# A change to a kernel

A Trainium2 kernel in Tile for eight cores. Each change is traced through the code before it is run; then its result is given, and at the end why.

## The inputs

From the reference program:

~~~python
kernel_name = 'mk_seq_preln_d1_jaxref_r4_2655cb'
~~~

The reference program's inputs, by name, type and shape, before any split over the cores:

~~~text
L0_attn_x: bfloat16 [8, 1024, 256]
L0_attn_W_dt: bfloat16 [256, 256]
L0_attn_b_dt: bfloat16 [256]
L0_attn_W_B: bfloat16 [8, 256]
L0_attn_W_C: bfloat16 [8, 256]
L0_attn_A_log: bfloat16 [256, 8]
L0_attn_D_param: bfloat16 [256]
L0_ffn_gate_w: bfloat16 [15, 256]
L0_ffn_fc1_w: bfloat16 [15, 512, 256]
L0_ffn_fc1_b: bfloat16 [15, 512]
L0_ffn_geglu_mult: bfloat16 [15, 256]
L0_ffn_fc2_w: bfloat16 [15, 256, 256]
L0_ffn_fc2_b: bfloat16 [15, 256]
L0_ffn_s_fc1_w: bfloat16 [1024, 256]
L0_ffn_s_fc1_b: bfloat16 [1024]
L0_ffn_s_geglu_mult: bfloat16 [512]
L0_ffn_s_fc2_w: bfloat16 [256, 512]
L0_ffn_s_fc2_b: bfloat16 [256]
~~~

## The kernel

This version passes the check below. Parts that the changes do not touch are left out, as marked.

~~~python
import concourse.tile as tile
from concourse import mybir
from concourse import bass
from concourse.masks import make_identity, make_upper_triangular
from contextlib import ExitStack
AF = mybir.ActivationFunctionType
OP = mybir.AluOpType
F32 = mybir.dt.float32
BF = mybir.dt.bfloat16
AX = mybir.AxisListType
L, D, N, E, F, FS = 1024, 256, 8, 15, 256, 512
NT = L // 128
CH = [(0, 256), (256, 256), (512, 256), (768, 128), (896, 128)]
LD = [(0, 256), (256, 256), (512, 256), (768, 256)]
GRP = [0, 0, 1]
UN = [(0, 2), (2, 2), (4, 3), (7, 1)]
CAP = [160, 128]
GTOK = [512, 384]
NCH = len(CH)
HMAX = 20.0
THR = 0.99 * HMAX * HMAX
def input_shard_spec():
    return {"L0_attn_x": (("core_a", "core_b", "hbm"), None, None)}
def kernel(tc, ins, outs):
    nc = tc.nc
    out = outs[0]
    ins = {k: (v[:, :, :] if len(v.shape) == 3 else v[:, :] if len(v.shape) == 2 else v[:]) for k, v in ins.items()}
    x = ins["L0_attn_x"]
    with ExitStack() as es:
        cp = es.enter_context(tc.sbuf_pool(name="const", bufs=1))
        sm = es.enter_context(tc.sbuf_pool(name="small", bufs=4))
        rt = es.enter_context(tc.sbuf_pool(name="route", bufs=2))
        ps = es.enter_context(tc.psum_pool(name="psmm", bufs=4))
        pa = es.enter_context(tc.psum_pool(name="psacc", bufs=1))
        p2 = es.enter_context(tc.psum_pool(name="pssm", bufs=2))
        dr = es.enter_context(tc.tile_pool(name="dram", bufs=1, space=bass.MemoryType.DRAM))
        pl_ = es.enter_context(tc.psum_pool(name="pstl", bufs=1))
        wks = ExitStack()
        wk = wks.enter_context(tc.sbuf_pool(name="wk", bufs=2))
        nc.scalar.preload_act_table_set("softplus")
        xs = cp.tile([128, NT, D], BF, name="xs")
# ... lines 42 to 44 left out
        wbc = cp.tile([32, D], BF, name="wbc")
        wdt = cp.tile([128, 2, D], BF, name="wdt")
        ve = cp.tile([4, 128], BF, name="ve")
        alog = cp.tile([128, 2, N], BF, name="alog")
        nc.scalar.dma_start(out=wdt[:], in_=ins["L0_attn_W_dt"].rearrange("(h p) d -> p h d", p=128))
        nc.scalar.dma_start(out=wbc[0:8, :], in_=ins["L0_attn_W_B"])
        nc.scalar.dma_start(out=wbc[8:16, :], in_=ins["L0_attn_W_C"])
        nc.scalar.dma_start(out=wbc[16:31, :], in_=ins["L0_ffn_gate_w"])
        nc.scalar.dma_start(out=ve[0:2, :], in_=ins["L0_attn_b_dt"].rearrange("(h p) -> h p", p=128))
        nc.scalar.dma_start(out=ve[2:4, :], in_=ins["L0_attn_D_param"].rearrange("(h p) -> h p", p=128))
        nc.scalar.dma_start(out=alog[:], in_=ins["L0_attn_A_log"].rearrange("(h p) n -> p h n", p=128))
        ident = cp.tile([128, 128], BF, name="ident")
        make_identity(nc, ident[:])
        tri = cp.tile([128, 128], BF, name="tri")
        make_upper_triangular(nc, tri[:], val=1.0, diag=False)
        ones = cp.tile([128, 128], BF, name="ones")
        nc.gpsimd.memset(ones[:], 1.0)
        mhalf = cp.tile([128, NT], F32, name="mhalf")
        nc.gpsimd.memset(mhalf[:], -0.5)
        c_, r_ = (0.1 + 0.001) / 2, (0.1 - 0.001) / 2
        kt = 0.5 / (r_ + 1e-8)
        cb = cp.tile([128, 1], F32, name="cb")
        nc.gpsimd.memset(cb[:], -c_ * kt)
        ioE = cp.tile([128, E], F32, name="ioE")
        for e in range(E):
            nc.gpsimd.memset(ioE[:, e:e + 1], float(e))
        fl = cp.tile([128, 12], F32, name="fl")
        nc.gpsimd.memset(fl[:], 0.0)
        fs = cp.tile([128, 5], F32, name="fs")
        fb = cp.tile([128, 16], BF, name="fb")
        nc.gpsimd.memset(fb[:], 0.0)
        fi = cp.tile([1, 1], mybir.dt.int32, name="fi")
        zt = cp.tile([128, 512], BF, name="zt")
        nc.gpsimd.memset(zt[:], 0.0)
        pwm = ps.tile([128, 512], F32, name="pwm", tag="mm")
        for i in range(14):
            nc.tensor.matmul(pwm[:], lhsT=zt[:, 0:128], rhs=zt[:], start=True, stop=True)
        mv = cp.tile([128, NT, 2], F32, name="mv")
        rstd = cp.tile([128, NT], F32, name="rstd")
        xln = rt.tile([128, NT, D], BF, name="xln", tag="xn", bufs=1)
        xlnT = cp.tile([128, 2, L], BF, name="xlnT")
        wdtT = cp.tile([128, 2, D], BF, name="wdtT")
        wbcT = cp.tile([128, 2, 32], BF, name="wbcT")
        bcT = cp.tile([16, L], BF, name="bcT")
        bcd = dr.tile([16, L], BF, name="bcd")
        cbd = dr.tile([16, L], BF, name="cbd")
        dt = cp.tile([128, 2, L], F32, name="dt")
        vf = cp.tile([128, 4], F32, name="vf")
        pt = ps.tile([128, 4], BF, name="pv", tag="mm")
        nc.tensor.transpose(pt[:], ve[:], ident[0:4, 0:4])
        nc.vector.tensor_copy(vf[:], pt[:])
        pt = ps.tile([128, 2, D], BF, name="pt", tag="mm")
        for h in range(2):
            for g in range(2):
                nc.tensor.transpose(pt[:, h, g * 128:(g + 1) * 128], wdt[:, g, h * 128:(h + 1) * 128], ident[:])
        nc.scalar.copy(wdtT[:], pt[:])
        pt = ps.tile([128, 2, 32], BF, name="pt", tag="mm")
        for h in range(2):
            nc.tensor.transpose(pt[:, h, 0:31], wbc[0:31, h * 128:(h + 1) * 128], ident[0:31, 0:31])
        nc.scalar.copy(wbcT[:, :, 0:31], pt[:, :, 0:31])
        sp = None
        for g in range(2):
            js = slice(g * 4, (g + 1) * 4)
            sl = slice(g * 512, (g + 1) * 512)
            for j in range(g * 4, (g + 1) * 4):
                st = sm.tile([128, 6], F32, name="st")
# ... lines 111 to 117 left out
            pt = ps.tile([128, 2, 512], BF, name="pt", tag="mm")
# ... lines 119 to 123 left out
            pb = pa.tile([16, 512], F32, name="pb", tag="acc")
# ... lines 125 to 128 left out
            for h in range(2):
                pz = ps.tile([128, 512], F32, name="pz", tag="mm")
# ... lines 131 to 133 left out
        As = cp.tile([128, 2, N], F32, name="As")
        Ar = cp.tile([128, 2, N], F32, name="Ar")
        dtx = cp.tile([128, 2, L], BF, name="dtx")
        with tc.issue_after(sp.ins):
            nc.scalar.activation(out=As[:], in_=alog[:], func=AF.Tanh, scale=0.5 / (5.0 + 1e-8))
            nc.scalar.activation(out=As[:], in_=As[:], func=AF.Exp, scale=10.0)
            kA = -0.5 / (8.0 + 1e-8)
            nc.vector.tensor_scalar(out=Ar[:], in0=As[:], scalar1=kA, scalar2=None, op0=OP.mult)
            for g in range(2):
                sl = slice(g * 512, (g + 1) * 512)
                nc.scalar.activation(out=dt[:, :, sl], in_=dt[:, :, sl], func=AF.Tanh, scale=kt, bias=cb[:])
                nc.vector.tensor_scalar(out=dt[:, :, sl], in0=dt[:, :, sl], scalar1=r_ / 0.5, scalar2=c_, op0=OP.mult, op1=OP.add)
                nc.vector.tensor_tensor(out=dtx[:, :, sl], in0=dt[:, :, sl], in1=xlnT[:, :, sl], op=OP.mult)
        dgD = cp.tile([128, 2, 128], BF, name="dgD")
        for h in range(2):
            nc.gpsimd.tensor_scalar(out=dgD[:, h, :], in0=ident[:], scalar1=vf[:, 2 + h:3 + h], scalar2=None, op0=OP.mult)
        def load_bc(c):
            t0, TC = LD[c]
            sl = slice(t0, t0 + TC)
            BB = wk.tile([128, N, TC], BF, name="BB")
            CC = wk.tile([128, N, TC], BF, name="CC")
            nc.sync.dma_start(out=BB[:], in_=bcd[0:8, sl].partition_broadcast(128))
            i = nc.sync.dma_start(out=CC[:], in_=bcd[8:16, sl].partition_broadcast(128))
            return BB, CC, i
        bc = [load_bc(0), load_bc(1)]
        vl = cp.tile([102, 128], BF, name="vl")
        b2 = cp.tile([16, D], BF, name="b2")
        s1T = cp.tile([128, 2, 2 * FS], BF, name="s1T")
        s2T = cp.tile([128, 4, D], BF, name="s2T")
        w1T = cp.tile([128, E, 2, 2 * F], BF, name="w1T")
        w2T = cp.tile([128, E, 2, D], BF, name="w2T")
        xsds, ysds = [], []
        for g in range(2):
            xsds.append(dr.tile([E * CAP[g] + GTOK[g], D], BF, name=f"xsd{g}"))
            ysds.append(dr.tile([E * CAP[g] + GTOK[g], D], BF, name=f"ysd{g}"))
        def zero(g):
            rows = E * CAP[g] // 120 // 2
            return nc.sync.dma_start(out=xsds[g][0:E * CAP[g], :].rearrange("(p j r) d -> p j (r d)", p=120, r=2),
                                     in_=zt[0:120].unsqueeze(1).to_broadcast([120, rows, 512]))
        with tc.issue_after(bc[1][2].ins):
            nc.sync.dma_start(out=vl[0:60, :], in_=ins["L0_ffn_fc1_b"].rearrange("e (q p) -> (e q) p", p=128))
            nc.sync.dma_start(out=vl[60:90, :], in_=ins["L0_ffn_geglu_mult"].rearrange("e (q p) -> (e q) p", p=128))
            nc.sync.dma_start(out=vl[90:98, :], in_=ins["L0_ffn_s_fc1_b"].rearrange("(q p) -> q p", p=128))
            nc.sync.dma_start(out=vl[98:102, :], in_=ins["L0_ffn_s_geglu_mult"].rearrange("(q p) -> q p", p=128))
            nc.sync.dma_start(out=b2[0:15, :], in_=ins["L0_ffn_fc2_b"])
            nc.sync.dma_start(out=b2[15:16, :], in_=ins["L0_ffn_s_fc2_b"].rearrange("(a d) -> a d", a=1))
            zl = zero(0)
            nc.sync.dma_start_transpose(out=s1T[:], in_=ins["L0_ffn_s_fc1_w"])
            nc.sync.dma_start_transpose(out=s2T[:], in_=ins["L0_ffn_s_fc2_w"])
        def weights(e0, e1):
            for e in range(e0, e1):
                nc.sync.dma_start_transpose(out=w1T[:, e], in_=ins["L0_ffn_fc1_w"][e])
                i = nc.sync.dma_start_transpose(out=w2T[:, e], in_=ins["L0_ffn_fc2_w"][e])
            return i
        with tc.issue_after(zl.ins):
            wi = weights(0, 5)
        vlf = cp.tile([128, 102], F32, name="vlf")
        ptv = ps.tile([128, 102], BF, name="ptv", tag="mm")
        nc.tensor.transpose(ptv[:], vl[:], ident[0:102, 0:102])
        nc.vector.tensor_copy(vlf[:], ptv[:])
        x2 = cp.tile([128, NT, D], F32, name="x2")
        xn = rt.tile([128, NT, D], BF, name="xn", bufs=1)
        x2nT = cp.tile([128, 2, L], BF, name="x2nT")
        hprev = [None, None]
        mv2 = cp.tile([128, NT, 2], F32, name="mv2")
        rs2 = cp.tile([128, NT], F32, name="rs2")
        das, dbs, hhs, hcs, pys = {}, {}, {}, {}, {}
        def da(c, h):
            t0, TC = LD[c]
            sl = slice(t0, t0 + TC)
            d = wk.tile([128, N * TC], F32, name="da", bufs=4)
            v = d[:].rearrange("p (s n t) -> p s n t", s=2, n=N) if c == 3 else d[:].rearrange("p (s n t) -> p s n t", s=1, n=N)
            for n in range(N):
                nc.scalar.activation(out=v[:, :, n, :], in_=dt[:, h, sl].rearrange("p (s t) -> p s t", s=v.shape[1]), func=AF.Tanh, scale=Ar[:, h, n:n + 1])
            nc.scalar.activation(out=d[:], in_=d[:], func=AF.Exp, scale=8.0 / 0.5)
            das[c, h] = v
            if c == 3:
                das[4, h] = v[:, 1:2]
        def dbx(c, h):
            t0, TC = LD[c]
            sl = slice(t0, t0 + TC)
            d = wk.tile([128, N * TC], BF, name="db")
            if c == 3:
                v = d[:].rearrange("p (s n t) -> p s n t", s=2, n=N)
                for i in range(2):
                    nc.vector.tensor_tensor(out=v[:, i], in0=bc[c][0][:, :, i * 128:(i + 1) * 128],
                                            in1=dtx[:, h, t0 + i * 128:t0 + (i + 1) * 128].unsqueeze(1).to_broadcast([128, N, 128]), op=OP.mult)
                dbs[4, h] = v[:, 1:2]
            else:
                v = d[:].rearrange("p (s n t) -> p s n t", s=1, n=N)
                nc.vector.tensor_tensor(out=v[:, 0], in0=bc[c][0][:], in1=dtx[:, h, sl].unsqueeze(1).to_broadcast([128, N, TC]), op=OP.mult)
            dbs[c, h] = v
        def scan(c, h):
            TC = CH[c][1]
            a, b = das[c, h][:, 0], dbs[c, h][:, 0]
            if c > 0:
                t8 = sm.tile([128, N], F32, name="t8")
                nc.vector.tensor_tensor(out=t8[:], in0=a[:, :, 0], in1=hprev[h][:], op=OP.mult)
                nc.vector.tensor_tensor(out=b[:, :, 0], in0=b[:, :, 0], in1=t8[:], op=OP.add)
            nc.vector.memset(a[:, :, 0:1], 0.0)
            hh = wk.tile([128, N, TC], BF, name="hh", bufs=2)
            nc.vector.tensor_tensor_scan(out=hh[:].rearrange("p n t -> p (n t)"), data0=a.rearrange("p n t -> p (n t)"),
                                         data1=b.rearrange("p n t -> p (n t)"), initial=0.0, op0=OP.mult, op1=OP.add)
            if c < NCH - 1:
                hl = sm.tile([128, N], BF, name=f"hl{h}")
                nc.vector.tensor_copy(hl[:], hh[:, :, TC - 1])
                hprev[h] = hl
            hhs[c, h] = hh
        def hcm(c, h, eng):
            TC = CH[c][1]
            CC = bc[min(c, 3)][1]
            o = 128 if c == 4 else 0
            hc = wk.tile([128, N, TC], BF, name=f"hc{h}", bufs=1)
            eng.tensor_tensor(out=hc[:], in0=hhs[c, h][:], in1=CC[:, :, o:o + TC], op=OP.mult)
            hcs[c, h] = hc
        def ymm(c, h):
            t0, TC = CH[c]
            J, j0 = TC // 128, t0 // 128
            k0 = (-t0) % 10
            nt = (TC - k0 + 9) // 10
            pgm = ps.tile([128, 32], F32, name="pgm", tag="mm")
            for n in range(N):
                v = hhs[c, h][:, n, k0::10]
                nc.tensor.matmul(pgm[0:nt, 0:nt], lhsT=v, rhs=v, start=n == 0, stop=n == N - 1)
            nc.vector.tensor_reduce(out=fl[0:nt, 2 * c + h:2 * c + h + 1], in_=pgm[0:nt, 0:nt], axis=AX.X, op=OP.max)
            if h == 0:
                pys[c] = p2.tile([128, J, D], F32, name="py", tag="sm")
            for jj in range(J):
                j = j0 + jj
                pyj[j] = pys[c][:, jj, :]
                o = pys[c][:, jj, h * 128:(h + 1) * 128]
                nc.tensor.matmul(o, lhsT=xlnT[:, h, j * 128:(j + 1) * 128], rhs=dgD[:, h, :], start=True, stop=False)
                nc.tensor.matmul(o, lhsT=ident[:], rhs=xs[:, j, h * 128:(h + 1) * 128], start=False, stop=False)
                for n in range(N):
                    nc.tensor.matmul(o, lhsT=hcs[c, h][:, n, jj * 128:(jj + 1) * 128], rhs=ident[:], start=False, stop=n == N - 1)
        def x2copy(c):
            t0, TC = CH[c]
            nc.scalar.copy(x2[:, t0 // 128:(t0 + TC) // 128, :], pys[c][:])
        pyj = {}
        plrs = {}
        def bn(u):
            j0, J = UN[u]
            for j in range(j0, j0 + J):
                st = sm.tile([128, 6], F32, name="st")
                nc.vector.bn_stats(st[:], pyj[j])
                nc.vector.bn_aggr(mv2[:, j, :], st[:])
            js = slice(j0, j0 + J)
            nc.vector.tensor_scalar(out=rs2[:, js], in0=mv2[:, js, 1], scalar1=1e-5, scalar2=None, op0=OP.add)
            nc.gpsimd.tensor_tensor(out=rs2[:, js], in0=rs2[:, js], in1=mhalf[:, js], op=OP.pow)
        def norm(u):
            j0, J = UN[u]
            t0, TC = j0 * 128, J * 128
            for j in range(j0, j0 + J):
                nc.vector.tensor_scalar(out=xn[:, j, :], in0=pyj[j], scalar1=mv2[:, j, 0:1], scalar2=rs2[:, j:j + 1], op0=OP.subtract, op1=OP.mult)
        def norm2(u):
            j0, J = UN[u]
            t0, TC = j0 * 128, J * 128
            pt = ps.tile([128, 2, TC], BF, name="pt", tag="mm")
            for jj in range(J):
                for h in range(2):
                    nc.tensor.transpose(pt[:, h, jj * 128:(jj + 1) * 128], xn[:, j0 + jj, h * 128:(h + 1) * 128], ident[:])
            (nc.scalar.copy if u == 2 else nc.vector.tensor_copy)(x2nT[:, :, t0:t0 + TC], pt[:])
            plr = ps.tile([128, 2, J + 1, 16], F32, name="plr", tag="mm")
            plrs[u] = plr
            for jj in range(J):
                j = j0 + jj
                for h in range(2):
                    nc.tensor.matmul(plr[:, 0, jj, 0:E], lhsT=x2nT[:, h, j * 128:(j + 1) * 128], rhs=wbcT[:, h, 16:31], start=h == 0, stop=h == 1)
        mkb = cp.tile([128, NT, E], BF, name="mkb")
        RT = {}
        lgA = cp.tile([128, NT, E], F32, name="lgA")
        m8A = cp.tile([128, NT, 8], F32, name="m8A")
        MA = cp.tile([128, NT, 3, E], BF, name="MA")
        def route1(c):
            j0, J = UN[c]
            dense = c == 3
            plr = plrs[c]
            js = slice(j0, j0 + J)
            lg, m8, M = lgA[:, js], m8A[:, js], MA[:, js]
            nc.vector.tensor_copy(lg, plr[:, 0, 0:J, 0:E])
            ix = rt.tile([128, J, 8], mybir.dt.uint32, name="ix")
            for jj in range(J):
                nc.vector.max(m8[:, jj, :], lg[:, jj, :])
            for jj in range(J):
                nc.vector.max_index(ix[:, jj, :], m8[:, jj, :], lg[:, jj, :])
            ixf = rt.tile([128, J, 3], F32, name="ixf")
            nc.vector.tensor_copy(ixf[:], ix[:, :, 0:3])
            sh4 = [128, J, 3, E]
            nc.vector.tensor_tensor(out=M, in0=ioE[:].unsqueeze(1).unsqueeze(1).to_broadcast(sh4),
                                    in1=ixf[:].unsqueeze(3).to_broadcast(sh4), op=OP.is_equal)
            with nc.allow_low_precision("sums of one-hot rows"):
                nc.vector.tensor_reduce(out=mkb[:, js, :], in_=M.rearrange("p j k e -> p j e k"), axis=AX.X, op=OP.add)
            RT[c] = dict(M=M)
            if not dense:
                first = UN[GRP.index(GRP[c])][0]
                for jj in range(J):
                    j = j0 + jj
                    for i in range(first, j):
                        nc.tensor.matmul(plr[:, 1, jj, 0:E], lhsT=ones[:], rhs=mkb[:, i, :], start=i == first, stop=False)
                    nc.tensor.matmul(plr[:, 1, jj, 0:E], lhsT=tri[:], rhs=mkb[:, j, :], start=j == first, stop=True)
                if c > 0:
                    for i in range(first, j0 + J):
                        nc.tensor.matmul(plr[:, 1, J, 0:E], lhsT=ones[:], rhs=mkb[:, i, :], start=i == first, stop=i == j0 + J - 1)
        def route2(c):
            j0, J = UN[c]
            g = GRP[c]
            sh4 = [128, J, 3, E]
            sh3 = [128, J, E]
            rk = rt.tile([128, J, E], F32, name="rk")
            nc.vector.scalar_tensor_tensor(out=rk[:], in0=ioE[:].unsqueeze(1).to_broadcast(sh3), scalar=float(CAP[g]), in1=plrs[c][:, 1, 0:J, 0:E], op0=OP.mult, op1=OP.add)
            t4 = rt.tile([128, J, 3, E], F32, name="t4", bufs=1)
            nc.vector.tensor_tensor(out=t4[:], in0=RT[c]["M"], in1=rk[:].unsqueeze(2).to_broadcast(sh4), op=OP.mult)
            posf = rt.tile([128, J, 3], F32, name="posf")
            nc.vector.tensor_reduce(out=posf[:], in_=t4[:], axis=AX.X, op=OP.add)
            posu = rt.tile([128, J * 3], mybir.dt.uint32, name="posu", bufs=4)
            nc.vector.tensor_copy(posu[:], posf[:].rearrange("p j k -> p (j k)"))
            RT[c]["posu"] = posu
            if c > 0:
                nc.vector.tensor_reduce(out=fl[:, 9 + c:10 + c], in_=plrs[c][:, 1, J, 0:E], axis=AX.X, op=OP.max)
        def scatter(c):
            j0, J = UN[c]
            g = GRP[c]
            for jj in range(J):
                for k in range(3):
                    i = jj * 3 + k
                    sc = nc.gpsimd.indirect_dma_start(out=xsds[g][:, :], out_offset=bass.IndirectOffsetOnAxis(ap=RT[c]["posu"][:, i:i + 1], axis=0),
                                                      in_=xn[:, j0 + jj, :], in_offset=None).ins
                    tc.declare_no_dep(sc, group=f"sc{g}", reason="the scatters write distinct rows")
                    tc.add_to_no_dep_group(f"sc{g}", sc)
                    yield
        def route3():
            J = NT
            sh4 = [128, J, 3, E]
            sh3 = [128, J, E]
            df = rt.tile([128, J, E], F32, name="df", bufs=1)
            nc.vector.tensor_tensor(out=df[:], in0=lgA[:], in1=m8A[:, :, 0:1].to_broadcast(sh3), op=OP.subtract)
            yield
            ex = rt.tile([128, J, E], F32, name="ex", bufs=1)
            nc.scalar.activation(out=df[:], in_=df[:], func=AF.Tanh, scale=0.5)
            dn = rt.tile([128, J, E], F32, name="dn", bufs=1)
            nc.vector.tensor_scalar(out=dn[:], in0=df[:], scalar1=-1.0, scalar2=1.0, op0=OP.mult, op1=OP.add)
            yield
            nc.vector.reciprocal(dn[:], dn[:])
            yield
            nc.vector.scalar_tensor_tensor(out=ex[:], in0=df[:], scalar=1.0, in1=dn[:], op0=OP.add, op1=OP.mult)
            yield
            z = rt.tile([128, J], F32, name="z", bufs=1)
            nc.vector.tensor_reduce(out=z[:], in_=ex[:], axis=AX.X, op=OP.add)
            yield
            nc.vector.tensor_tensor(out=ex[:], in0=ex[:], in1=mkb[:], op=OP.mult)
            yield
            s3 = rt.tile([128, J], F32, name="s3", bufs=1)
            nc.vector.tensor_reduce(out=s3[:], in_=ex[:], axis=AX.X, op=OP.add)
            yield
            nc.vector.scalar_tensor_tensor(out=s3[:], in0=z[:], scalar=1e-20, in1=s3[:], op0=OP.mult, op1=OP.add)
            yield
            nc.vector.reciprocal(s3[:], s3[:])
            yield
            comb = rt.tile([128, J, 16], BF, name="comb", bufs=1)
            nc.vector.memset(comb[:, :, 15:16], 1.0)
            yield
            nc.vector.tensor_tensor(out=ex[:], in0=ex[:], in1=s3[:].unsqueeze(2).to_broadcast(sh3), op=OP.mult)
            yield
            nc.vector.tensor_copy(comb[:, :, 0:E], ex[:])
            yield
            t5 = rt.tile([128, J, 3, E], BF, name="t5", bufs=1)
            nc.vector.tensor_tensor(out=t5[:], in0=MA[:], in1=comb[:, :, 0:E].unsqueeze(2).to_broadcast(sh4), op=OP.mult)
            yield
            w = rt.tile([128, J, 3], F32, name="w", bufs=1)
            nc.vector.tensor_reduce(out=w[:], in_=t5[:], axis=AX.X, op=OP.add)
            yield
            RT["w"] = w
            RT["ex"] = ex
            RT["comb"] = comb
        def route3b():
            J = NT
            comb = RT["comb"]
            cbT = rt.tile([16, L], BF, name="cbT", bufs=1)
            ptc = ps.tile([16, L], BF, name="ptc", tag="mm")
            for jj in range(J):
                nc.tensor.transpose(ptc[:, jj * 128:(jj + 1) * 128], comb[:, jj, :], ident[:])
            nc.vector.tensor_copy(cbT[:], ptc[:])
            RT["cbT"] = cbT
        def fold(e, eng):
            for q in range(2):
                m = vlf[:, 60 + 2 * e + q:61 + 2 * e + q]
                if eng is nc.scalar:
                    nc.scalar.activation(out=w2T[:, e, q, :], in_=w2T[:, e, q, :], func=AF.Copy, scale=m)
                else:
                    eng.tensor_scalar(out=w2T[:, e, q, :], in0=w2T[:, e, q, :], scalar1=m, scalar2=None, op0=OP.mult)
        def fold_s():
            for q in range(4):
                nc.vector.tensor_scalar(out=s2T[:, q, :], in0=s2T[:, q, :], scalar1=vlf[:, 98 + q:99 + q], scalar2=None, op0=OP.mult)
        def gate(a, ge, px, b, dve, xb):
            if dve:
                nc.vector.scalar_tensor_tensor(out=a, in0=px, scalar=b, in1=ge, op0=OP.add, op1=OP.mult)
            else:
                nc.scalar.activation(out=xb, in_=px, func=AF.Identity, bias=b)
        sha = {}
        def shared1(c, dve):
            t0, TC = CH[c]
            sl = slice(t0, t0 + TC)
            a = wk.tile([128, 4, TC], BF, name="as")
            sha[c] = a
            for q2 in range(2):
                pg = ps.tile([128, 2, TC], F32, name="pg", tag="mm")
                px = ps.tile([128, 2, TC], F32, name="px", tag="mm")
                for i in range(2):
                    q = q2 * 2 + i
                    for k in range(2):
                        nc.tensor.matmul(pg[:, i, :], lhsT=s1T[:, k, FS + q * 128:FS + (q + 1) * 128], rhs=x2nT[:, k, sl], start=k == 0, stop=k == 1)
                for i in range(2):
                    q = q2 * 2 + i
                    for k in range(2):
                        nc.tensor.matmul(px[:, i, :], lhsT=s1T[:, k, q * 128:(q + 1) * 128], rhs=x2nT[:, k, sl], start=k == 0, stop=k == 1)
                ge = wk.tile([128, 2, TC], BF, name="ge")
                xb = wk.tile([128, 2, TC], BF, name="xb") if not dve else ge
                for i in range(2):
                    q = q2 * 2 + i
                    nc.scalar.activation(out=ge[:, i, :], in_=pg[:, i, :], func=AF.Gelu, bias=vlf[:, 94 + q:95 + q])
                    gate(a[:, q, :], ge[:, i, :], px[:, i, :], vlf[:, 90 + q:91 + q], dve, xb[:, i, :])
                if not dve:
                    nc.gpsimd.tensor_tensor(out=a[:, q2 * 2:q2 * 2 + 2, :], in0=ge[:], in1=xb[:], op=OP.mult)
        def shared2(c):
            t0, TC = CH[c]
            J, j0 = TC // 128, t0 // 128
            a = sha[c]
            pc = p2.tile([128, J, D], F32, name="pc", tag="sm")
            for jj in range(J):
                nc.tensor.matmul(pc[:, jj, :], lhsT=RT["cbT"][:, (j0 + jj) * 128:(j0 + jj + 1) * 128], rhs=b2[:], start=True, stop=False)
                for q in range(4):
                    nc.tensor.matmul(pc[:, jj, :], lhsT=a[:, q, jj * 128:(jj + 1) * 128], rhs=s2T[:, q, :], start=False, stop=q == 3)
            js = slice(j0, j0 + J)
            nc.vector.tensor_tensor(out=x2[:, js, :], in0=pc[:], in1=x2[:, js, :], op=OP.add)
        NE = [3, 5]
        def xload(g):
            ne = NE[g]
            for e0 in range(0, E, ne):
                xT = wk.tile([128, 2, ne * CAP[g]], BF, name=f"xT{g}", tag="db" if g == 1 and e0 < 10 else "xT", bufs=2)
                nc.sync.dma_start_transpose(out=xT[:], in_=xsds[g][e0 * CAP[g]:(e0 + ne) * CAP[g], :])
                yield xT
        def experts(g, xts):
            C = CAP[g]
            ne = NE[g]
            tail = C - 128
            st = {}
            def second(e):
                a, ysb, pt2 = st.pop(e)
                i3 = e % ne
                e0 = e - i3
                py = pa.tile([128, D], F32, name="pyy", tag="acc")
                for q in range(2):
                    nc.tensor.matmul(py[:], lhsT=a[:, q, 0:128], rhs=w2T[:, e, q, :], start=q == 0, stop=q == 1)
                nc.scalar.copy(ysb[:, i3, :], py[:])
                if tail:
                    for q in range(2):
                        nc.tensor.matmul(pt2[i3 * 32:(i3 + 1) * 32, :], lhsT=a[:, q, 128:C], rhs=w2T[:, e, q, :], start=q == 0, stop=q == 1,
                                         tile_position=(0, i3 * 32))
                if i3 == ne - 1:
                    nc.sync.dma_start(out=ysds[g][e0 * C:(e0 + ne) * C, :].rearrange("(e c) d -> c e d", c=C)[0:128], in_=ysb[:])
                    if tail:
                        yst = wk.tile([96, D], BF, name="yst")
                        nc.scalar.copy(yst[:], pt2[0:96, :])
                        for i in range(ne):
                            nc.sync.dma_start(out=ysds[g][(e0 + i) * C + 128:(e0 + i + 1) * C, :], in_=yst[i * 32:(i + 1) * 32, :])
            lag = 1 + g
            for e0 in range(0, E, ne):
                xT = next(xts)
                ysb = wk.tile([128, ne, D], BF, name="ysb")
                pt2 = pl_.tile([128, D], F32, name="pt2", tag="tl") if tail else None
                for e in range(e0, e0 + ne):
                    o = (e - e0) * C
                    if g == 0:
                        pg = ps.tile([128, 2, C], F32, name="pg", tag="mm")[:]
                        px = ps.tile([128, 2, C], F32, name="px", tag="mm")[:]
                    else:
                        pe = ps.tile([128, 4, C], F32, name="peb", tag="mm")
                        pg, px = pe[:, 0:2], pe[:, 2:4]
                    for q in range(2):
                        for k in range(2):
                            nc.tensor.matmul(pg[:, q, :], lhsT=w1T[:, e, k, F + q * 128:F + (q + 1) * 128], rhs=xT[:, k, o:o + C], start=k == 0, stop=k == 1)
                    for q in range(2):
                        for k in range(2):
                            nc.tensor.matmul(px[:, q, :], lhsT=w1T[:, e, k, q * 128:(q + 1) * 128], rhs=xT[:, k, o:o + C], start=k == 0, stop=k == 1)
                    dve = g == 1 or e >= 10
                    ge = wk.tile([128, 2, C], BF, name="gee")
                    xb = ge if dve else wk.tile([128, 2, C], BF, name="xbe")
                    a = wk.tile([128, 2, C], BF, name="ae", bufs=3)
                    for q in range(2):
                        nc.scalar.activation(out=ge[:, q, :], in_=pg[:, q, :], func=AF.Gelu, bias=vlf[:, 4 * e + 2 + q:4 * e + 3 + q])
                    for q in range(2):
                        gate(a[:, q, :], ge[:, q, :], px[:, q, :], vlf[:, 4 * e + q:4 * e + q + 1], dve, xb[:, q, :])
                    if not dve:
                        nc.gpsimd.tensor_tensor(out=a[:], in0=ge[:], in1=xb[:], op=OP.mult)
                    st[e] = (a, ysb, pt2)
                    if e >= lag:
                        second(e - lag)
                    yield
            for e in range(E - lag, E):
                second(e)
        def dense_last():
# ... lines 535 to 537 left out
            fin = wk.tile([128, 1, D], BF, name="find", bufs=1)
            def second(e):
                a = st.pop(e)
                py = pa.tile([128, D], F32, name="pyd", tag="acc")
                for q in range(2):
                    nc.tensor.matmul(py[:], lhsT=a[:, q, :], rhs=w2T[:, e, q, :], start=q == 0, stop=q == 1)
                o = fin[:, 0, :] if e == E - 1 else x2[:, j, :]
                nc.vector.scalar_tensor_tensor(out=o, in0=py[:], scalar=RT["ex"][:, j, e:e + 1], in1=x2[:, j, :], op0=OP.mult, op1=OP.add)
            for e in range(E):
                pe = ps.tile([128, 4, 128], F32, name="pe", tag="mm")
                for q in (2, 3, 0, 1):
                    for k in range(2):
                        nc.tensor.matmul(pe[:, q, :], lhsT=w1T[:, e, k, q * 128:(q + 1) * 128], rhs=x2nT[:, k, t0:t0 + 128], start=k == 0, stop=k == 1)
                ge = wk.tile([128, 2, 128], BF, name="ged", bufs=2)
                a = wk.tile([128, 2, 128], BF, name="ad", bufs=3)
# ... lines 553 to 562 left out
        def combine(c):
            t0, TC = CH[c]
            J, j0 = TC // 128, t0 // 128
            u = min(c, 2)
            g = GRP[u]
            fin = wk.tile([128, J, D], BF, name="fin", bufs=3) if c < 3 else wk.tile([128, 1, D + 16], BF, name="fin3", bufs=1)
            RT["fin", c] = fin
            gtt = wk.tile([128, 8, D], BF, name="gtt", tag=("hh", "hh", "hc0", "hc1")[c], bufs=(2, 2, 1, 1)[c])
            for jj in range(J):
                for k in range(3):
                    ii = (j0 + jj - UN[u][0]) * 3 + k
                    nc.gpsimd.indirect_dma_start(out=gtt[:, jj * 3 + k, :], out_offset=None, in_=ysds[g][:, :],
                                                 in_offset=bass.IndirectOffsetOnAxis(ap=RT[u]["posu"][:, ii:ii + 1], axis=0))
            yield
            for jj in range(J):
                j = j0 + jj
                for k in range(3):
                    o = fin[:, jj, 0:D] if k == 2 else x2[:, j, :]
                    nc.vector.scalar_tensor_tensor(out=o, in0=gtt[:, jj * 3 + k, :], scalar=RT["w"][:, j, k:k + 1], in1=x2[:, j, :], op0=OP.mult, op1=OP.add)
                    yield None
            yield fin
        def send(c, fin):
            t0, TC = CH[c]
            J = TC // 128
            W = fin.shape[-1]
            every = wk.tile([128, 8, J, W], BF, name="every", tag="da", bufs=4)
# ... lines 589 to 592 left out
            for i in range(2):
                if J == 2:
                    sel, rr, tt = every[:, :, i, 0:D], slice(0, 8), t0 + i * 128
                else:
                    sel, rr, tt = every[:, i * 4:(i + 1) * 4, 0, 0:D], slice(i * 4, (i + 1) * 4), t0
                nc.sync.dma_start(out=out[rr, tt:tt + 128, :].rearrange("r p d -> p r d"), in_=sel)
            return every
        def flags():
            nc.gpsimd.tensor_tensor(out=fs[:], in0=fl[:, 0:10:2], in1=fl[:, 1:10:2], op=OP.add)
            nc.gpsimd.tensor_scalar(out=fb[:, 0:5], in0=fs[:], scalar1=THR, scalar2=None, op0=OP.is_ge)
            for g in range(2):
                nc.gpsimd.tensor_scalar(out=fb[:, 5 + g:6 + g], in0=fl[:, 10 + g:11 + g], scalar1=CAP[g] + 0.5, scalar2=None, op0=OP.is_ge)
        def flags_sum():
            pf = ps.tile([128, 16], F32, name="pf", tag="mm")
            nc.tensor.matmul(pf[:], lhsT=ones[:], rhs=fb[:], start=True, stop=True)
            nc.scalar.copy(RT["fin", 3][:, 0, D:D + 16], pf[:])
        def slow():
            V, P, A, T = nc.vector, nc.gpsimd, nc.scalar, nc.tensor
            with tc.sbuf_pool(name="fb1", bufs=1) as f1:
                onf = f1.tile([128, 128], F32, name="onf")
                V.memset(onf[:], 1.0)
                half = f1.tile([128, 1], F32, name="half")
                V.memset(half[:], 0.5)
                cs = f1.tile([128, 2 * N], F32, name="cs")
                for c in range(4):
                    t0 = c * 256
                    sl = slice(t0, t0 + 256)
                    B_ = f1.tile([128, N, 256], BF, name="B_")
                    C_ = f1.tile([128, N, 256], BF, name="C_")
                    nc.sync.dma_start(out=B_[:], in_=bcd[0:8, sl].partition_broadcast(128))
                    nc.sync.dma_start(out=C_[:], in_=bcd[8:16, sl].partition_broadcast(128))
                    a = f1.tile([128, 2 * N, 256], F32, name="a_")
                    b = f1.tile([128, 2 * N, 256], F32, name="b_")
                    hf = f1.tile([128, 2 * N, 256], F32, name="hf")
                    hc = f1.tile([128, 2 * N, 256], BF, name="hc_")
                    for h in range(2):
                        for n in range(N):
                            A.activation(out=a[:, h * N + n, :], in_=dt[:, h, sl], func=AF.Tanh, scale=Ar[:, h, n:n + 1])
                        V.tensor_tensor(out=b[:, h * N:(h + 1) * N, :], in0=B_[:], in1=dtx[:, h, sl].unsqueeze(1).to_broadcast([128, N, 256]), op=OP.mult)
                    A.activation(out=a[:], in_=a[:], func=AF.Exp, scale=16.0)
                    lo = 0
                    while lo < 256:
# ... lines 635 to 637 left out
                        sa = f1.tile([128, 2 * N * 10], F32, name="sa", bufs=2)
                        sb = f1.tile([128, 2 * N * 10], F32, name="sb", bufs=2)
                        sh = f1.tile([128, 2 * N * 10], F32, name="sh", bufs=2)
# ... lines 641 to 643 left out
                        if t0 + lo > 0:
                            t8 = f1.tile([128, 2 * N], F32, name="t8_", bufs=2)
# ... lines 646 to 650 left out
                        if hit < 256:
                            sq = f1.tile([128, 2 * N], F32, name="sq", bufs=2)
                            s1 = f1.tile([128, 1], F32, name="s1", bufs=2)
                            s2 = f1.tile([128, 1], F32, name="s2", bufs=2)
                            V.tensor_tensor(out=sq[:], in0=cs[:], in1=cs[:], op=OP.mult)
                            V.tensor_reduce(out=s1[:], in_=sq[:], axis=AX.X, op=OP.add)
                            pn = ps.tile([128, 1], F32, name="pn", tag="mm")
# ... lines 658 to 669 left out
                    for jj in range(2):
                        j = c * 2 + jj
                        py = p2.tile([128, D], F32, name="pys", tag="sm")
# ... lines 673 to 679 left out
                        st = sm.tile([128, 6], F32, name="st")
# ... lines 681 to 684 left out
                        xq = f1.tile([128, D], BF, name="xq", bufs=2)
                        V.tensor_scalar(out=xq[:], in0=x2[:, j, :], scalar1=mv2[:, j, 0:1], scalar2=rs2[:, j:j + 1], op0=OP.subtract, op1=OP.mult)
                        pt = ps.tile([128, 2, 128], BF, name="pts", tag="mm")
# ... lines 688 to 690 left out
                        pl = ps.tile([128, E], F32, name="pls", tag="mm")
# ... lines 692 to 694 left out
            with tc.sbuf_pool(name="fb2", bufs=1) as f1:
                sh3, sh4 = [128, NT, E], [128, NT, 3, E]
                ix = f1.tile([128, NT, 8], mybir.dt.uint32, name="ix_")
                ixf = f1.tile([128, NT, 3], F32, name="ixf_")
# ... lines 699 to 703 left out
                mk = f1.tile(sh3, F32, name="mk_")
                V.tensor_reduce(out=mk[:], in_=MA[:].rearrange("p j k e -> p j e k"), axis=AX.X, op=OP.add)
                ex = f1.tile(sh3, F32, name="ex_")
                V.tensor_tensor(out=ex[:], in0=lgA[:], in1=m8A[:, :, 0:1].to_broadcast(sh3), op=OP.subtract)
                A.activation(out=ex[:], in_=ex[:], func=AF.Exp)
                z = f1.tile([128, NT], F32, name="z_")
                s3 = f1.tile([128, NT], F32, name="s3_")
# ... lines 711 to 715 left out
                comb = f1.tile([128, NT, 16], BF, name="comb_")
                V.memset(comb[:, :, 15:16], 1.0)
                V.tensor_tensor(out=comb[:, :, 0:E], in0=ex[:], in1=s3[:].unsqueeze(2).to_broadcast(sh3), op=OP.mult)
                cbT = f1.tile([16, L], BF, name="cbT_")
                ptc = ps.tile([16, L], BF, name="ptc_", tag="mm")
# ... lines 721 to 724 left out
                fn = f1.tile([128, NT, D], BF, name="fn")
                ev = f1.tile([128, 8, NT, D], BF, name="ev")
                for g in range(L // 256):
                    sl = slice(g * 256, (g + 1) * 256)
                    CB = f1.tile([128, E, 256], BF, name="CB", bufs=2)
                    nc.sync.dma_start(out=CB[:], in_=cbd[0:15, sl].partition_broadcast(128))
                    accs = [p2.tile([128, D], F32, name="accs", tag="sm") for _ in range(2)]
# ... lines 732 to 734 left out
                    def unit(wT, ox, og, bx, bg, cw, w2, last):
                        px = ps.tile([128, 2, 256], F32, name="px_", tag="mm")
                        pg = ps.tile([128, 2, 256], F32, name="pg_", tag="mm")
# ... lines 738 to 742 left out
                        ge = f1.tile([128, 2, 256], BF, name="ge_", bufs=2)
                        aa = f1.tile([128, 2, 256], BF, name="aa_", bufs=2)
# ... lines 745 to 765 left out
        V, P, A = nc.vector, nc.gpsimd, nc.scalar
        ET = mybir.EngineType
        with tc.manual_schedule(engines={ET.DVE, ET.Activation, ET.Pool, ET.PE}):
            def adv(gen, n=1):
                r = None
                for _ in range(n):
                    r = next(gen, None)
                return r
            da(0, 0); dbx(0, 0); dbx(0, 1); da(0, 1)
            with tc.issue_after(wi.ins):
                bc.append(load_bc(2))
            with tc.issue_after(bc[2][2].ins):
                wi = weights(5, 11)
            scan(0, 0); hcm(0, 0, P); ymm(0, 0); da(1, 0)
# ... lines 780 to 783 left out
            norm(0); norm2(0); ymm(1, 0); ymm(1, 1); fold_s(); x2copy(0); da(3, 0)
            with tc.issue_after(wi.ins):
                bc.append(load_bc(3))
            with tc.issue_after(bc[3][2].ins):
                wi = weights(11, E)
            with tc.issue_after(wi.ins):
                zero(1)
            fold(0, P); fold(1, P)
            route1(0); bn(1); dbx(2, 0); route2(0); norm(1); norm2(1); x2copy(1)
            S = scatter(0); adv(S, 9); da(3, 1)
            dbx(2, 1); route1(1); fold(5, V); fold(6, V); route2(1)
            S = scatter(1); adv(S, 9)
            xts = xload(0)
            EA = experts(0, xts)
            scan(2, 0); hcm(2, 0, V); fold(2, A); fold(3, A); fold(4, A)
            shared1(0, True)
            scan(2, 1); hcm(2, 1, V); dbx(3, 0); dbx(3, 1); fold(7, P); fold(8, V)
            adv(EA, 2); ymm(2, 0)
# ... lines 802 to 806 left out
            S = scatter(2); norm(3); adv(S, 9); fold(13, V); norm2(3); x2copy(4); adv(EA); fold(14, V); route1(3)
            R3 = route3()
            adv(EA, 20)
            xts = iter(list(xload(1)))
            shared1(1, True)
            EB = experts(1, xts)
            C0 = combine(0); C1 = combine(1); C2 = combine(2); C3 = combine(3)
# ... lines 814 to 830 left out
            send(1, f1)
            shared1(2, True); shared1(3, True); shared2(2); shared2(3); shared1(4, True)
            DL = dense_last()
            flags()
# ... lines 835 to 844 left out
            fr = sm.tile([1, 1], F32, name="fr", bufs=1)
# ... lines 846 to 853 left out
~~~

## The check

Each version is built for the chip and then run in the instruction-level simulator with its race detector on. The run must end, and the outputs must be finite and agree with the reference within bounds. A version can fail by a data race, a semaphore race, a deadlock, NaN or inf, wrong values, a read of memory that it has not written, or a refusal by the build. The simulator fills memory that was never written with NaN and refuses most reads of bytes that still belong to an earlier tile. Tile gives a tile its slot at its first write; tiles of one tag take their slots in the order in which the code first writes them, while other ready work may be reordered; a deadlock over slots is found when the kernel is built. The race detector takes semaphore waits and drains, with what follows from them, as order. Queue order serves between TensorE's matmuls and transposes, except in the row-tile case below; on another engine it does not order a compute instruction's write after an earlier compute instruction's read, whatever the distance. It also counts as data races, when nothing orders them, two engines on one PSUM bank and 32-partition quadrant, reads included; two matmuls from different row tiles of one tiling mode into one bank and quadrant; and two Pool instructions in which different Q7 cores both read or both write the same 16 partitions, the cores being counted from each operand's start partition. A wait on an engine's compute instruction covers its earlier compute instructions. Most reads of SBUF or PSUM bytes last written under another tensor's name are refused, padding included.

## Change 1, to the kernel above

~~~diff
--- before.py
+++ after.py
@@ -17,6 +17,7 @@
 CAP = [160, 128]
 GTOK = [512, 384]
 NCH = len(CH)
+BIG = 4096
 HMAX = 20.0
 THR = 0.99 * HMAX * HMAX
 def input_shard_spec():
@@ -68,12 +69,18 @@
         ioE = cp.tile([128, E], F32, name="ioE")
         for e in range(E):
             nc.gpsimd.memset(ioE[:, e:e + 1], float(e))
-        fl = cp.tile([128, 12], F32, name="fl")
+        fl = cp.tile([128, 13], F32, name="fl")
         nc.gpsimd.memset(fl[:], 0.0)
         fs = cp.tile([128, 5], F32, name="fs")
         fb = cp.tile([128, 16], BF, name="fb")
         nc.gpsimd.memset(fb[:], 0.0)
         fi = cp.tile([1, 1], mybir.dt.int32, name="fi")
+        ebase = cp.tile([1, 2, E], BF, name="ebase")
+        lim = cp.tile([128, 2, E], F32, name="lim")
+        for g in range(2):
+            nc.gpsimd.tensor_scalar(out=ebase[:, g, :], in0=ioE[0:1, :], scalar1=float(CAP[g]), scalar2=None, op0=OP.mult)
+            nc.gpsimd.tensor_scalar(out=lim[:, g, :], in0=ioE[:], scalar1=float((1 - BIG) * CAP[g]), scalar2=float(-BIG * (CAP[g] - 1)), op0=OP.mult, op1=OP.add)
+        tlb = pl_.tile([128, 512], F32, name="tlb")
         zt = cp.tile([128, 512], BF, name="zt")
         nc.gpsimd.memset(zt[:], 0.0)
         pwm = ps.tile([128, 512], F32, name="pwm", tag="mm")
@@ -164,8 +171,8 @@
         w2T = cp.tile([128, E, 2, D], BF, name="w2T")
         xsds, ysds = [], []
         for g in range(2):
-            xsds.append(dr.tile([E * CAP[g] + GTOK[g], D], BF, name=f"xsd{g}"))
-            ysds.append(dr.tile([E * CAP[g] + GTOK[g], D], BF, name=f"ysd{g}"))
+            xsds.append(dr.tile([E * CAP[g], D], BF, name=f"xsd{g}"))
+            ysds.append(dr.tile([E * CAP[g], D], BF, name=f"ysd{g}"))
         def zero(g):
             rows = E * CAP[g] // 120 // 2
             return nc.sync.dma_start(out=xsds[g][0:E * CAP[g], :].rearrange("(p j r) d -> p j (r d)", p=120, r=2),
@@ -251,11 +258,10 @@
             J, j0 = TC // 128, t0 // 128
             k0 = (-t0) % 10
             nt = (TC - k0 + 9) // 10
-            pgm = ps.tile([128, 32], F32, name="pgm", tag="mm")
+            o = 256 + (c * 2 + h) * 26 if c < 3 else 412 + ((c - 3) * 2 + h) * 13
             for n in range(N):
                 v = hhs[c, h][:, n, k0::10]
-                nc.tensor.matmul(pgm[0:nt, 0:nt], lhsT=v, rhs=v, start=n == 0, stop=n == N - 1)
-            nc.vector.tensor_reduce(out=fl[0:nt, 2 * c + h:2 * c + h + 1], in_=pgm[0:nt, 0:nt], axis=AX.X, op=OP.max)
+                nc.tensor.matmul(tlb[0:nt, o:o + nt], lhsT=v, rhs=v, start=n == 0, stop=n == N - 1)
             if h == 0:
                 pys[c] = p2.tile([128, J, D], F32, name="py", tag="sm")
             for jj in range(J):
@@ -293,7 +299,7 @@
                 for h in range(2):
                     nc.tensor.transpose(pt[:, h, jj * 128:(jj + 1) * 128], xn[:, j0 + jj, h * 128:(h + 1) * 128], ident[:])
             (nc.scalar.copy if u == 2 else nc.vector.tensor_copy)(x2nT[:, :, t0:t0 + TC], pt[:])
-            plr = ps.tile([128, 2, J + 1, 16], F32, name="plr", tag="mm")
+            plr = ps.tile([128, 2, J, 16], F32, name="plr", tag="mm")
             plrs[u] = plr
             for jj in range(J):
                 j = j0 + jj
@@ -310,7 +316,7 @@
             plr = plrs[c]
             js = slice(j0, j0 + J)
             lg, m8, M = lgA[:, js], m8A[:, js], MA[:, js]
-            nc.vector.tensor_copy(lg, plr[:, 0, 0:J, 0:E])
+            nc.vector.tensor_copy(lg, plr[:, 0, :, 0:E])
             ix = rt.tile([128, J, 8], mybir.dt.uint32, name="ix")
             for jj in range(J):
                 nc.vector.max(m8[:, jj, :], lg[:, jj, :])
@@ -328,28 +334,31 @@
                 first = UN[GRP.index(GRP[c])][0]
                 for jj in range(J):
                     j = j0 + jj
+                    nc.tensor.matmul(plr[:, 1, jj, 0:E], lhsT=ones[0:1, :], rhs=ebase[:, GRP[c], :], start=True, stop=False)
                     for i in range(first, j):
-                        nc.tensor.matmul(plr[:, 1, jj, 0:E], lhsT=ones[:], rhs=mkb[:, i, :], start=i == first, stop=False)
-                    nc.tensor.matmul(plr[:, 1, jj, 0:E], lhsT=tri[:], rhs=mkb[:, j, :], start=j == first, stop=True)
-                if c > 0:
-                    for i in range(first, j0 + J):
-                        nc.tensor.matmul(plr[:, 1, J, 0:E], lhsT=ones[:], rhs=mkb[:, i, :], start=i == first, stop=i == j0 + J - 1)
+                        nc.tensor.matmul(plr[:, 1, jj, 0:E], lhsT=ones[:], rhs=mkb[:, i, :], start=False, stop=False)
+                    nc.tensor.matmul(plr[:, 1, jj, 0:E], lhsT=tri[:], rhs=mkb[:, j, :], start=False, stop=True)
         def route2(c):
             j0, J = UN[c]
             g = GRP[c]
             sh4 = [128, J, 3, E]
             sh3 = [128, J, E]
             rk = rt.tile([128, J, E], F32, name="rk")
-            nc.vector.scalar_tensor_tensor(out=rk[:], in0=ioE[:].unsqueeze(1).to_broadcast(sh3), scalar=float(CAP[g]), in1=plrs[c][:, 1, 0:J, 0:E], op0=OP.mult, op1=OP.add)
+            nc.vector.scalar_tensor_tensor(out=rk[:], in0=plrs[c][:, 1, :, 0:E], scalar=float(BIG), in1=lim[:, g:g + 1, :].to_broadcast(sh3), op0=OP.mult, op1=OP.add)
+            nc.vector.tensor_tensor(out=rk[:], in0=rk[:], in1=plrs[c][:, 1, :, 0:E], op=OP.max)
             t4 = rt.tile([128, J, 3, E], F32, name="t4", bufs=1)
             nc.vector.tensor_tensor(out=t4[:], in0=RT[c]["M"], in1=rk[:].unsqueeze(2).to_broadcast(sh4), op=OP.mult)
             posf = rt.tile([128, J, 3], F32, name="posf")
             nc.vector.tensor_reduce(out=posf[:], in_=t4[:], axis=AX.X, op=OP.add)
-            posu = rt.tile([128, J * 3], mybir.dt.uint32, name="posu", bufs=4)
+            posu = rt.tile([128, J * 3], mybir.dt.uint32, name="posu")
             nc.vector.tensor_copy(posu[:], posf[:].rearrange("p j k -> p (j k)"))
             RT[c]["posu"] = posu
-            if c > 0:
-                nc.vector.tensor_reduce(out=fl[:, 9 + c:10 + c], in_=plrs[c][:, 1, J, 0:E], axis=AX.X, op=OP.max)
+            RT[c]["posf"] = posf
+        def gather_rows(c):
+            posg = rt.tile([128, UN[c][1] * 3], mybir.dt.uint32, name="posg", bufs=3)
+            nc.gpsimd.tensor_scalar(out=posg[:], in0=RT[c]["posf"][:].rearrange("p j k -> p (j k)"), scalar1=float(E * CAP[GRP[c]] - 1), scalar2=None, op0=OP.min)
+            nc.vector.tensor_reduce(out=fl[:, 10 + c:11 + c], in_=RT[c]["posf"][:], axis=AX.XY, op=OP.max)
+            RT[c]["posg"] = posg
         def scatter(c):
             j0, J = UN[c]
             g = GRP[c]
@@ -357,7 +366,7 @@
                 for k in range(3):
                     i = jj * 3 + k
                     sc = nc.gpsimd.indirect_dma_start(out=xsds[g][:, :], out_offset=bass.IndirectOffsetOnAxis(ap=RT[c]["posu"][:, i:i + 1], axis=0),
-                                                      in_=xn[:, j0 + jj, :], in_offset=None).ins
+                                                      in_=xn[:, j0 + jj, :], in_offset=None, bounds_check=E * CAP[g] - 1, oob_is_err=False).ins
                     tc.declare_no_dep(sc, group=f"sc{g}", reason="the scatters write distinct rows")
                     tc.add_to_no_dep_group(f"sc{g}", sc)
                     yield
@@ -500,7 +509,7 @@
             for e0 in range(0, E, ne):
                 xT = next(xts)
                 ysb = wk.tile([128, ne, D], BF, name="ysb")
-                pt2 = pl_.tile([128, D], F32, name="pt2", tag="tl") if tail else None
+                pt2 = tlb[:, 0:D] if tail else None
                 for e in range(e0, e0 + ne):
                     o = (e - e0) * C
                     if g == 0:
@@ -572,7 +581,7 @@
                 for k in range(3):
                     ii = (j0 + jj - UN[u][0]) * 3 + k
                     nc.gpsimd.indirect_dma_start(out=gtt[:, jj * 3 + k, :], out_offset=None, in_=ysds[g][:, :],
-                                                 in_offset=bass.IndirectOffsetOnAxis(ap=RT[u]["posu"][:, ii:ii + 1], axis=0))
+                                                 in_offset=bass.IndirectOffsetOnAxis(ap=RT[u]["posg"][:, ii:ii + 1], axis=0))
             yield
             for jj in range(J):
                 j = j0 + jj
@@ -598,10 +607,11 @@
                 nc.sync.dma_start(out=out[rr, tt:tt + 128, :].rearrange("r p d -> p r d"), in_=sel)
             return every
         def flags():
+            nc.vector.tensor_reduce(out=fl[0:26, 0:6], in_=tlb[0:26, 256:412].rearrange("p (c t) -> p c t", t=26), axis=AX.X, op=OP.max)
+            nc.vector.tensor_reduce(out=fl[0:13, 6:10], in_=tlb[0:13, 412:464].rearrange("p (c t) -> p c t", t=13), axis=AX.X, op=OP.max)
             nc.gpsimd.tensor_tensor(out=fs[:], in0=fl[:, 0:10:2], in1=fl[:, 1:10:2], op=OP.add)
             nc.gpsimd.tensor_scalar(out=fb[:, 0:5], in0=fs[:], scalar1=THR, scalar2=None, op0=OP.is_ge)
-            for g in range(2):
-                nc.gpsimd.tensor_scalar(out=fb[:, 5 + g:6 + g], in0=fl[:, 10 + g:11 + g], scalar1=CAP[g] + 0.5, scalar2=None, op0=OP.is_ge)
+            nc.gpsimd.tensor_scalar(out=fb[:, 5:8], in0=fl[:, 10:13], scalar1=BIG - 0.5, scalar2=None, op0=OP.is_ge)
         def flags_sum():
             pf = ps.tile([128, 16], F32, name="pf", tag="mm")
             nc.tensor.matmul(pf[:], lhsT=ones[:], rhs=fb[:], start=True, stop=True)
@@ -793,6 +803,7 @@
             S = scatter(0); adv(S, 9); da(3, 1)
             dbx(2, 1); route1(1); fold(5, V); fold(6, V); route2(1)
             S = scatter(1); adv(S, 9)
+            gather_rows(0); gather_rows(1)
             xts = xload(0)
             EA = experts(0, xts)
             scan(2, 0); hcm(2, 0, V); fold(2, A); fold(3, A); fold(4, A)
@@ -807,6 +818,7 @@
             S = scatter(2); norm(3); adv(S, 9); fold(13, V); norm2(3); x2copy(4); adv(EA); fold(14, V); route1(3)
             R3 = route3()
             adv(EA, 20)
+            gather_rows(2)
             xts = iter(list(xload(1)))
             shared1(1, True)
             EB = experts(1, xts)
~~~

### Trace

1. The diff, hunk by hunk.
 - `BIG = 4096` is a new constant.
 - `fl` grows from 12 to 13 columns. New SBUF tiles are `ebase` [1,2,15] bf16 and `lim` [128,2,15] fp32, both written by Pool. New PSUM tile `tlb` [128,512] fp32 comes from `pl_` (bufs=1) under its own tag.
 - `xsds`/`ysds` lose their `GTOK[g]` extra rows.
 - `ymm`: `pgm` and its per-chunk `tensor_reduce` are gone; the Gram matmuls write `tlb[0:nt, o:o + nt]`.
 - `plr` loses its slot J, and the copy from it is respelled.
 - `route1`: a K=1 matmul with `ebase` opens each rank group; the count matmuls are gone.
 - `route2`: `rk` is computed by two DVE ops; `posu` goes from 4 slots to the pool's 2; `posf` is kept.
 - `gather_rows` is new: `posg` (3 slots) and `fl[:, 10 + c]`.
 - The scatter gets `bounds_check`; the gather uses `posg`.
 - `pt2` becomes `tlb[:, 0:D]`.
 - `flags` reduces `tlb` in two DVE ops, and Pool tests `fl[:, 10:13]`.
 - Three `gather_rows` calls are placed in the schedule.

2. PSUM space: `ps` 4 banks, `pa` 1, `p2` 2, `pl_` 1, total 8. `tlb` is 512 × 4 = 2048 bytes, one bank, and the old tag "tl" no longer exists. The eight banks still suffice.

3. `ebase` and `lim`: Pool reads `ioE` after the memsets, every operand starts at partition 0, and so each Q7 core meets its own partitions. Is `ebase` exact in bf16? The largest value is 160·14 = 2240 = 35·64, and every 160e is 5e·32 with 5e ≤ 70, so at most 7 significant bits; 128e is also exact. Exact.

4. Rank matmuls: the K=1 matmul has start=True, the later ones start=False, the last stop=True. For c=0, jj=0: `ebase`, then `tri`; for c=1, jj=0 (j=2): `ebase`, ones × mkb 0 and 1, then `tri`. Each group finishes before the next one opens in the bank, so a later start's clearing of bits cuts no open sum. A K=1 matmul uses a narrow row tile at row 0 and the next a full K=128 array: these are not two row tiles of one tiling mode, which is the case the check names. TensorE queue order then serves. Closed.

5. `rk`: with position p = eC + r, the first op gives 4096p + lim = eC + 4096(r − C + 1). For r = C−1 it gives eC, and the max keeps p. For r = C it gives eC + 4096, above E·C = 2400 or 1920, so the row is out of bounds and dropped. Magnitudes: lim reaches about −4095·2240 − 4096·159 = −9.82 million and 4096p about 11 million, below 2^24, so fp32 is exact. Each op has one PSUM input, as the Trainium skill's PSUM page demands for VectorE. Holds.

6. Slots. `posu` is written for c = 0, 1, 2 (the dense unit gets `route1(3)` and no `route2` call). The third first-write waits for the scatters of c=0, which are issued before it, and the gathers no longer read `posu`. `posf` also has 2 slots; the third write waits for `gather_rows(0)`, placed after `S = scatter(1); adv(S, 9)`. The `route2(2)` call lies in left-out lines, but `plr` of unit 2 is not yet made at that point, since `norm2(2)` does not appear in printed lines before it. `gather_rows(2)` comes after `scatter(2)`. `posg` has three slots for three tiles. No cycle.

7. Gather bounds: `posg` is min(posf, E·CAP−1), at most 2399 or 1919, inside the shortened `ysds`. Each `ysds` row is written: rows 0..127 of each expert by `ysb`, rows 128..159 of group 0 by `yst`. `xsds` is zeroed in full by `zero(g)`. Nothing printed reads the removed rows. `fl[:, 10:13]` is written for c = 0, 1, 2, and columns 5:8 of `fb` receive three flags. Pool reads SBUF only. Closed.

8. `tlb` sharing: the Gram blocks lie in columns 256..463 and `pt2` in 0..255. Can a Gram `start` damage `pt2`? It clears the has_written bits of the bank in quadrant 0, not data, by the Trainium skill's PSUM page. The two `pt2` matmuls of one q loop are consecutive and so are the eight Gram matmuls; on PE, in code order under `manual_schedule`, no group is cut. All contract over K=128, with column tiles only. ScalarE's `yst` copy meets PE in the same bank; both go through one tensor, whose same-bank accesses by two engines Tile serializes. Closed.

9. The Gram block sizes against the reads in `flags`. The two reads are `tlb[0:26, 256:412]` as six blocks of 26×26 and `tlb[0:13, 412:464]` as four of 13×13. Are all blocks filled? By `k0 = (-t0) % 10` and `nt = (TC - k0 + 9) // 10`:
 - c=0: t0=0, k0=0, nt = 265//10 = 26. Filled.
 - c=1: t0=256, k0=4, nt = 261//10 = 26. Filled.
 - c=2: t0=512, k0=8, nt = 257//10 = 25. The slice `8::10` of 256 is 8, 18, ..., 248, which is 25 elements.
 - c=3: t0=768, k0=2, nt = 135//10 = 13. Filled.
 - c=4: t0=896, k0=4, nt = 133//10 = 13. Filled.
 For c=2 the offsets are 256 + 4·26 = 360 and 386. The matmuls write rows 0..24 of columns 360..384 and 386..410. The read covers rows 0..25 and columns 360..411.

10. Does anything else write the gap: columns 385 and 411 of rows 0..25, and row 25 of columns 360..410? `pt2` writes columns 0..255 only. The other Gram blocks end at column 359 or begin at 412. The diff adds no memset of `tlb`, and left-out unchanged lines cannot name a tile that the diff introduces. `tlb` is the only tile in its bank, so no older data lies there; the PSUM page says that unnamed partitions of a written quadrant keep their data. The old reduce read `pgm[0:nt, 0:nt]` and matched the written square; the new read does not. The first DVE reduce in `flags` therefore takes never-written PSUM words, on every schedule.

11. Consequence within the run: `flags()` is called unconditionally near the end, before the branch value is formed. The simulator's fill is NaN there, and in rows 0..24 the reduce for c=2 includes column 385 or 411. Whether the read itself is named or the NaN in `fl` is reported, the source is the unwritten read. Shape and engine of the reduce are legal: 156 = 6·26 and 52 = 4·13, output [26,6] and [13,4].

12. Weighing: ranks, bounds, slots and bank sharing close. The one fault is the 25-wide c=2 blocks read as 26-wide, certain on any order. The forecast is a read of never-written memory at the first reduce in `flags`, with NaN on the way as the nearest other label.

Verdict before the run: it reads memory that it has not written, or goes out of bounds (chance of passing: 4 in 100).

### Result

The version read memory that it had not written, or went out of bounds.

~~~text
concourse.bass_interp.WorkerFailure: Worker process crashed during simulation: 1 (exit code 1), 2 (exit code 1), 3 (exit code 1), 4 (exit code 1), 5 (exit code 1), 6 (exit code 1), 7 (exit code 1), 8 (exit code 1)
Worker 1 raised RuntimeError: Attempt to read data for psum tensor tlb_179 (id: 1) accessed memory that's partially uninitialized
(The other workers' errors are in this exception's `raised`, and on stderr.)
~~~

## Trying a fix

Steps 9 and 10 found it. The message's psum tensor `tlb_179` is `tlb`; its partially uninitialized part is row 25 and columns 385 and 411 of the 25-wide c=2 blocks. Reading those blocks at their written size needs no filler in the shared bank.

~~~diff
--- before.py
+++ after.py
@@ -608,5 +608,6 @@
             return every
         def flags():
-            nc.vector.tensor_reduce(out=fl[0:26, 0:6], in_=tlb[0:26, 256:412].rearrange("p (c t) -> p c t", t=26), axis=AX.X, op=OP.max)
+            nc.vector.tensor_reduce(out=fl[0:26, 0:4], in_=tlb[0:26, 256:360].rearrange("p (c t) -> p c t", t=26), axis=AX.X, op=OP.max)
+            nc.vector.tensor_reduce(out=fl[0:25, 4:6], in_=tlb[0:25, 360:412].rearrange("p (c t) -> p c t", t=26)[:, :, 0:25], axis=AX.X, op=OP.max)
             nc.vector.tensor_reduce(out=fl[0:13, 6:10], in_=tlb[0:13, 412:464].rearrange("p (c t) -> p c t", t=13), axis=AX.X, op=OP.max)
             nc.gpsimd.tensor_tensor(out=fs[:], in0=fl[:, 0:10:2], in1=fl[:, 1:10:2], op=OP.add)
~~~

All three reads now cover only written squares: four of 26, two of 25 and four of 13. Row 25 of `fl[:, 4:6]` keeps the zero of its memset. The new operand is a slice of a rearranged view, with shapes [25, 2, 25] and, reduced over the last axis, [25, 2]. No tile or bank is added. What remains is a second fault in the flag sums, the gathers or the later stores, which the crash may have hidden. Chance of passing: 88 in 100.

The patched version passed the check.

The run confirms that the reads limited to written squares pass, and that the crash hid no second fault that the check can see; the patched version was not run on a chip. The patch cures the fault: no unwritten word enters a reduce, and no block goes unread. It gives up the single reduce over all six wide blocks for two. Another place to mend would be the writer's side, by zeroing the gaps of `tlb` before the Gram matmuls.

## Why change 1 failed

The deciding rule, that a read of memory never written is refused, comes from the check. Before the change each chunk had its own `pgm`, and its reduce took `pgm[0:nt, 0:nt]`, the same square that the matmuls had written, so a width of 25 did no harm.

A chip could be harmed too: the Trainium skill's PSUM page says that nothing resets data within a process, so the gap can hold an earlier kernel's leftovers, and the wide reduce takes them into `fl` and the threshold flags. A large leftover could wrongly raise a flag.

The trace in hindsight. Step 9 decided it by computing `nt` per chunk and finding 25 at c=2; step 10 closed the gap columns and row 25 against every other writer. Step 6 reaches a true end by a weak reason: that `norm2(2)` "does not appear in printed lines before it" proves nothing, since neither it nor `route2(2)` is printed as a call at all and lines before that point are left out. The order follows from the data instead: `route2(2)` reads `plrs[2]`, which `norm2(2)` makes from rows of `xn` that `norm(2)` takes from `pyj[4]` on, and `ymm` sets those only after `scan(2, 0)`, printed below `gather_rows(0)`. The result settles step 11's doubt between a refused read and a NaN: the read itself was refused. Recounted and right: `nt` 26, 26, 25, 13, 13; offsets 360 and 386; 2240 = 35·64; the eight banks. The patched version keeps the changed scatter, gather and rank lines, which supports steps 2 to 8 in the simulator only.

To carry over. When separate PSUM tiles, each reduced over its written square, are packed into one tile read by a fixed-width reduce, compute the block size for every chunk and find a writer for each word that the wide read covers.
